# A change to a kernel

A Trainium2 kernel in raw Bass. Each change is traced through the code before it is run; then its result is given, and at the end why.

## The inputs

From the reference program:

~~~python
kernel_name = 'mk_metaformer_d1_conv_nhwc512_r4_04e763'
~~~

The reference program's inputs, by name, type and shape:

~~~text
x: float32 [4, 32, 49, 128]
L0_conv_Wq: float32 [128, 128]
L0_conv_Wk: float32 [128, 128]
L0_conv_Wv: float32 [128, 128]
L0_conv_Wp: float32 [128, 128]
L0_conv_bp: float32 [128]
L0_conv_wq: float32 []
L0_conv_wk: float32 []
L0_conv_wv: float32 []
L0_conv_wa: float32 []
L0_conv_wp: float32 []
L0_ffn_Wg: float32 [128, 8]
L0_ffn_W1: float32 [8, 128, 512]
L0_ffn_b1: float32 [8, 512]
L0_ffn_W2: float32 [8, 512, 128]
L0_ffn_b2: float32 [8, 128]
~~~

## The kernel

This version passes the check below. Parts that the changes do not touch are left out, as marked.

~~~python
from contextlib import ExitStack
import concourse.bass as bass
from concourse import mybir
ALU = mybir.AluOpType
ACT = mybir.ActivationFunctionType
AX = mybir.AxisListType
F32 = mybir.dt.float32
BF16 = mybir.dt.bfloat16
F32R = mybir.dt.float32r
I32 = mybir.dt.int32
F16 = mybir.dt.float16
class Steps:
# ... lines 13 to 20 left out
def metaformer_block(nc, x, Wq, Wk, Wv, Wp, bp, lif_w, Wg, W1, b1, W2, b2, out):
    T, B, N, C = x.shape
    TB = T * B
    E, _, HID = W1.shape
    HB = HID // 128
    HEADS = 8
    D = C // HEADS
# ... lines 28 to 30 left out
    TOK = TB * N
    TILES = TOK // 128
    R = 7
    G = TILES // R
    SB = 8
    BLOCKS = TB // SB
    BC = SB * N
    LAG = 3
# ... lines 39 to 41 left out
    W = R * 128
    GATE_CUTS = [0, 7, 15, 23, 30, 36, 39, 42, 45, TILES]
    GR = max(b - a for a, b in zip(GATE_CUTS, GATE_CUTS[1:]))
    BT = BLOCKS // T
    CHOOSE_FROM = 11
    SHARE1_AT = 10
# ... lines 48 to 50 left out
    ROWS = 256
    SENDING = 5
    HALVES = ROWS // 128
    CAP = TOK + ROWS
    PIECES = 2 * TOK // ROWS + E - 1
    PIECES += -PIECES % 4
    PAYLOAD = C + 2
    SKIPPED = 2.0 ** 20
    COUNTS = -(-TOK // ROWS)
    assert 2 * TOK % ROWS == 0
# ... lines 61 to 66 stand in the diff
    GATES = len(GATED)
    def tiles(phase, g):
        return GATED[g] if phase else (R * g, R * g + R)
# ... lines 70 to 74 left out
    def sent_until(g):
        return 16 * 2 * sum(GATED[i][1] - GATED[i][0] for i in range(g % SENDING, g, SENDING))
# ... lines 77 to 79 left out
    norm2_slot = {g: norm2_block(g) + LAG + 1 for g in range(GATES)}
    END = max(norm2_slot.values()) + 2
    share1_slot = {}
# ... lines 83 to 88 stand in the diff
        return [g for g in range(GATES) if norm2_slot[g] + behind == slot]
# ... lines 90 to 108 left out
    norm_rank = {x: i for i, x in enumerate(norm_order)}
    item_rank, ring = {}, {}
    for s in range(-1, END):
# ... lines 112 to 117 stand in the diff
            return ctx.enter_context(nc.sbuf_tensor(name, shape, dt))
# ... lines 119 to 125 stand in the diff
        spikes = [sb(f"spikes{i}", [128, 3, SB, NPAD], BF16) for i in range(2)]
        H_all = sb("H_all", [128, 3, 4, SB, N])
        H = [H_all[:, i] for i in range(3)]
# ... lines 129 to 136 left out
        VY = sb("VY", [128, BT, BC])
# ... lines 138 to 141 left out
        identf = sb("identf", [128, 128])
# ... lines 143 to 160 left out
        W2_s = sb("W2_s", [128, E, HB, C])
        b1r = sb("b1r", [E * HB, 128])
        b1c = sb("b1c", [128, E * HB])
        b2b = sb("b2b", [128, E, C])
        rank = sb("rank", [128, E])
        score = sb("score", [128, TILES, 2])
        XG = [sb(f"XG{i}", [128, GR, PAYLOAD]) for i in range(SENDING)]
        w1_high = [sb(f"w1_high{i}", [128, HID], F32R) for i in range(2)]
        w1_low = [sb(f"w1_low{i}", [128, HID], F32R) for i in range(2)]
        rows_high = [sb(f"rows_high{i}", [128, ROWS], F32R) for i in range(2)]
        rows_low = [sb(f"rows_low{i}", [128, ROWS], F32R) for i in range(2)]
        pad_rows = sb("pad_rows", [128, HALVES, PAYLOAD])
# ... lines 173 to 178 left out
        before = sb("before", [128, 128], BF16)
        all_ones = sb("all_ones", [128, 128], BF16)
        filled = sb("filled", [128, E])
        place = [sb(f"place{i}", [128, 2, GR], I32) for i in range(SENDING)]
        upto = sb("upto", [128, E, E])
        region = sb("region", [128, E])
        counts_at = sb("counts_at", [128, COUNTS])
        piece_no = sb("piece_no", [128, PIECES])
        count1 = sb("count1", [128, 5, E])
        piece_rank = sb("piece_rank", [128, PIECES])
        piece_f = sb("piece_f", [128, 2, PIECES])
        piece_expert = sb("piece_expert", [128, PIECES], I32)
        piece_start = sb("piece_start", [128, PIECES], I32)
        region_end = sb("region_end", [128, E], I32)
        rows_in = [sb(f"rows_in{i}", [128, HALVES, PAYLOAD]) for i in range(DEEP)]
# ... lines 194 to 211 stand in the diff
        by_token = nc.dram_tensor("by_token", (2 * TOK, C), F32, kind="Internal").ap()
# ... lines 213 to 215 left out
        ffn_in = sem("ffn_in")
        w1_in = sem("w1_in")
# ... lines 218 to 223 left out
        w_turned = sem("w_turned")
# ... lines 225 to 230 left out
        token_ready = sem("token_ready")
        xn_ready = sem("xn_ready")
        xt_turned = sem("xt_turned")
        ring_done = sem("ring_done")
        ring_copied = sem("ring_copied")
# ... lines 236 to 241 left out
        y_copied = sem("y_copied")
# ... lines 243 to 248 left out
        osp_ready = sem("osp_ready")
        osp_turned = sem("osp_turned")
        res_added = sem("res_added")
# ... lines 252 to 257 stand in the diff
        share1_ready = sem("share1_ready")
# ... lines 259 to 262 left out
        first_ready = sem("first_ready")
        filled_ready = sem("filled_ready")
        ranked = sem("ranked")
        place_ready = sem("place_ready")
        scattered = [sem(f"scattered{i}") for i in range(SENDING)]
        region_ready = sem("region_ready")
        pieces_ready = sem("pieces_ready")
        padded = sem("padded")
        piece_in = [sem(f"piece_in{i}") for i in range(DEEP)]
        piece_read = sem("piece_read")
        piece_turned = sem("piece_turned")
        piece_copied = sem("piece_copied")
        w1_set = sem("w1_set")
        w2_set = sem("w2_set")
        up_done = sem("up_done")
        gelu_done = sem("gelu_done")
        down_done = sem("down_done")
        rows_ready = sem("rows_ready")
        rows_taken = sem("rows_taken")
        rows_sent = [sem(f"rows_sent{i}") for i in range(DEEP)]
# ... lines 283 to 288 left out
        def _(sp):
# ... lines 290 to 302 left out
            sp.wait_ge(rows_padded, 16)
            def reshape_y(i):
                block = y_rows[i * YROWS:i * YROWS + YROWS, :]
                sp.wait_ge(y_copied, i + 1)
                with nc.allow_non_contiguous_dma(reason="a channel's tokens of one image"):
                    sp.dma_start(block[0:BC, :].rearrange("r c -> (r c)").rearrange("(b c n) -> c b n", b=SB, n=N),
                                 y_cols[i % 2][:]).then_inc(y_out[i % 2], 16)
                sp.wait_ge(y_out[i % 2], 16 * (i // 2 + 1))
# ... lines 311 to 338 stand in the diff
            for g in range(G):
                sp.dma_start(shares[g], by_token_v[:, R * g:R * g + R]).then_inc(shares_in[g], 16)
            for g in range(G):
                sp.wait_ge(out_ready, g + 1)
                sp.dma_start(out_v[:, R * g:R * g + R, :], X[:, R * g:R * g + R, :]).then_inc(stored, 16)
            sp.wait_ge(stored, 16 * G)
        @block.gpsimd
        def _(pool):
# ... lines 347 to 376 left out
            pool.memset(chosen[:], 0.0).then_inc(consts, 1)
# ... lines 378 to 398 stand in the diff
                pool.sem_inc(rows_taken, 1)
                for a in range(HALVES):
# ... lines 401 to 406 stand in the diff
            with nc.allow_non_contiguous_dma(reason="a column of biases"):
                for i, w in enumerate((Wq, Wk, Wv, Wp)):
# ... lines 409 to 419 left out
            def normalise(phase, g):
# ... lines 421 to 423 left out
                elif g >= SENDING:
                    act.wait_ge(scattered[g % SENDING], sent_until(g))
                k0, k1 = tiles(phase, g)
                for n in range(k0, k1):
                    dst = XG[g % SENDING][:, n - k0, 0:C] if phase else XN[:, n - k0, :]
                    m = nc.scalar.activation(dst, X[:, n, :], ACT.Identity, scale=ln[:, phase, 5, n:n + 1],
                                             bias=ln[:, phase, 1, n:n + 1])
                m.then_inc(xn_ready, 1)
            def copy_item(item):
# ... lines 433 to 439 stand in the diff
                                         ACT.Copy).then_inc(ring_copied, 1)
                    return
                slot = b + (LAG if w == 3 else 0)
# ... lines 443 to 469 left out
            def copy_y(i):
# ... lines 471 to 473 left out
                nc.scalar.activation(y_cols[i % 2][:].rearrange("p b n -> p (b n)"), PS[:, Y_BANK, 0:BC],
                                     ACT.Copy, scale=D ** -0.5).then_inc(y_copied, 1)
            def gate_exponents():
# ... lines 477 to 483 stand in the diff
                    act.wait_ge(w_turned, 1)
                    nc.scalar.activation(wT[:].rearrange("p a c -> p (a c)"), PS[:, 0, :],
                                         ACT.Copy).then_inc(w_ready, 1)
# ... lines 487 to 489 left out
                for it in ring[slot][0][:1]:
                    copy_item(it)
                if 1 <= slot <= BLOCKS:
# ... lines 493 to 537 stand in the diff
                for r in range(R):
                    n = R * g + r
                    m = nc.scalar.activation(shares[g][:, r, 1, :], shares[g][:, r, 1, :], ACT.Copy,
# ... lines 541 to 543 left out
        def _(v):
# ... lines 545 to 548 left out
            def chain(ins):
                steps.wait(do(ins))
# ... lines 551 to 559 left out
                    norm_mark["sum"] = do(v.tensor_tensor(l[:, 0, :], s[:, 1, :], s[:, 4, :], ALU.add))
# ... lines 561 to 703 left out
                    gate_mark["place"] = do(v.tensor_tensor(
                        t, small[:, 0:n, :], filled[:].unsqueeze(1).to_broadcast([128, n, E]), ALU.add))
# ... lines 706 to 731 left out
            def gate_stage(slot, point):
                for g in gate_group(slot, 1):
                    rank_rows(g, point)
                for g in range(G):
                    if slot == share1_slot[g] and point == SHARE1_AT:
# ... lines 737 to 742 stand in the diff
                for stage in range(6):
# ... lines 744 to 774 left out
            def split_wp():
# ... lines 776 to 778 left out
                chain(v.tensor_tensor(wres[:, 0, :], WpT, wpT[:, 0, :], ALU.subtract))
                chain(v.tensor_copy(wpT[:, 1, :], wres[:, 0, :]))
# ... lines 781 to 786 stand in the diff
            prepare_states()
            v.wait_ge(consts, NCONST)
# ... lines 789 to 794 stand in the diff
                    h, cur = H[slot % 3], slice(lo, hi)
                    last = ("qkv", 3, slot - LAG, 0) if slot >= LAG else ("qkv", 2, slot, 0)
                    v.wait_ge(ring_copied, item_rank[last] + 1)
# ... lines 798 to 830 left out
                    if slot >= LAG:
# ... lines 832 to 835 left out
                        if slot >= BLOCKS:
                            v.wait_ge(osp_ready, ob + 1)
# ... lines 838 to 843 left out
                    split_wp()
# ... lines 845 to 920 stand in the diff
                rows = X[:, R * g:R * g + R, :]
# ... lines 922 to 927 left out
                v.tensor_tensor(rows, rows, shares[g][:, :, 1, :], ALU.add).then_inc(out_ready, 1)
        @block.tensor
        def _(pe):
# ... lines 931 to 934 left out
            m.then_inc(w_turned, 1)
            pe.matmul(PS[:, GATE_BANK, 0:E], ones[:], Wg_s[:], start=True, stop=True).then_inc(wg_summed, 1)
            pe.wait_ge(w_ready, 1)
# ... lines 938 to 945 stand in the diff
                    k0, k1 = (k - first for k in turn_cuts(w, b)[c])
                    pe.wait_ge(xn_ready, norm_rank[w, b] + 1)
                    for r in range(k0, k1):
                        m = pe.transpose(bank[:, (r - k0) * 128:(r - k0) * 128 + 128], XN[:, r, :], identf[:])
                    m.then_inc(ring_done, 1)
                    if item == last_turn(w, b):
                        pe.wait_ge(ring_done, n + 1)
# ... lines 953 to 987 left out
            def query(i):
                pe.wait_ge(kv_masked, i + 1)
                if i:
                    pe.wait_ge(y_copied, i)
# ... lines 992 to 995 left out
            def turn_out(g):
# ... lines 997 to 1002 stand in the diff
# ... lines 1003 to 1006 left out
            def logits1(g):
                pe.wait_ge(wg_split, 1)
# ... lines 1009 to 1014 stand in the diff
# ... lines 1015 to 1017 left out
                m.then_inc(share1_done, 1)
# ... lines 1019 to 1031 left out
            def count_before(g):
# ... lines 1033 to 1035 left out
                for r in range(n):
# ... lines 1037 to 1042 stand in the diff
                for phase, g in norms(slot):
# ... lines 1044 to 1050 left out
                if 1 <= slot <= BLOCKS:
                    key_value(slot - 1)
# ... lines 1053 to 1105 stand in the diff
_INS = ["x", "L0_conv_Wq", "L0_conv_Wk", "L0_conv_Wv", "L0_conv_Wp", "L0_conv_bp", "lif_w", "L0_ffn_Wg",
# ... lines 1107 to 1124 left out
~~~

## The check

Each version is built for the chip and then run in the instruction-level simulator with its race detector on. The run must end, and the outputs must be finite and agree with the reference within bounds. A version can fail by a data race, a semaphore race, a deadlock, NaN or inf, wrong values, a read of memory that it has not written, or a refusal by the build. The simulator fills memory that was never written with NaN and refuses most reads of bytes that still belong to an earlier tile.

## Change 1, to the kernel above

~~~diff
--- before.py
+++ after.py
@@ -61,6 +61,20 @@
     AHEAD = 2
     DEEP = 4
     assert PIECES % DEEP == 0
+    EARLY_GATES = 4
+    EARLY = -(-(2 * 128 * GATE_CUTS[EARLY_GATES] - E * (ROWS - 1)) // ROWS)
+    B1_SLOT = 4
+    W1_FROM = 11
+    PAD_AT = 15
+    STEP_AT = {(16, 20): 0, (17, 9): 1, (17, 15): 2, (17, 21): 3, (18, 9): 4, (18, 15): 5, (18, 21): 6,
+               (19, 9): 7, (19, 15): 8, (19, 21): 9}
+    ONE_BANK = 12
+    def turn_bank(j):
+        return 7 if j >= ONE_BANK and j % 2 else 0
+    def down_bank(j):
+        return 6 if j >= ONE_BANK and j % 2 else 1
+    def steps_in(slot):
+        return [k for (at, point), k in STEP_AT.items() if at == slot]
     x_v = x.rearrange("t b n c -> (t b n) c").rearrange("(k p) c -> p k c", p=128)
     out_v = out.rearrange("t b n c -> (t b n) c").rearrange("(k p) c -> p k c", p=128)
     GATED = list(zip(GATE_CUTS[:-1], GATE_CUTS[1:]))
@@ -83,6 +97,7 @@
     for g in range(G):
         share1_slot[g] = min(s for s in range(END) if s > norm1_slot[g] and s not in share1_slot.values()
                              and s not in norm2_slot.values())
+    assert B1_SLOT not in share1_slot.values() and B1_SLOT not in norm2_slot.values()
     assert all(share1_slot[(GATED[g][1] - 1) // R] < norm2_slot[g] for g in range(GATES))
     assert all(norm2_slot[g] < norm2_slot[g + 1] for g in range(GATES - 1))
     def gate_group(slot, behind):
@@ -112,6 +127,11 @@
         ring[s] = ring_items(s)
         for it in ring[s][0] + ring[s][1]:
             item_rank[it] = len(item_rank)
+    RING, KVT_BANK, KV_BANK, Y_BANK, GATE_BANK, OUT_BANK, UP_BANK = 0, 2, 3, 5, 6, 7, 2
+    slot_items = {s: sum(len(ring[i][0] + ring[i][1]) for i in range(-1, s)) for s in range(-1, END)}
+    TAIL_ITEMS = [item_rank[it] for s in range(BLOCKS, END) for it in ring[s][0] + ring[s][1]]
+    def ring_bank(n):
+        return OUT_BANK if n in TAIL_ITEMS else RING + n % 2
     ctx = ExitStack()
     with ctx:
         def sb(name, shape, dt=F32):
@@ -119,7 +139,6 @@
         def sem(name):
             return ctx.enter_context(nc.semaphore(name))
         PS = ctx.enter_context(nc.psum_tensor("PS", [128, 8, 512], F32))
-        RING, KVT_BANK, KV_BANK, Y_BANK, GATE_BANK, OUT_BANK = 0, 2, 3, 5, 6, 7
         X = sb("X", [128, TILES, C])
         XN = sb("XN", [128, R, C])
         xT = sb("xT", [128, TOK])
@@ -194,18 +213,20 @@
         target = [sb(f"target{i}", [128, HALVES], I32) for i in range(DEEP)]
         lneps1 = sb("lneps1", [128, 1])
         lneps2 = sb("lneps2", [128, 1])
-        gelu_first = sb("gelu_first", [128, 1])
+        done256 = sb("done256", [128, E + 1])
+        early_upto = sb("early_upto", [128, E])
         hid = [sb(f"hid{i}", [128, HB, ROWS]) for i in range(2)]
         w2_now = [sb(f"w2_now{i}", [128, HB * C])[:] for i in range(2)]
         rows_out = [osp[:].bitcast(F32)[:, i * ROWS:(i + 1) * ROWS].rearrange("p (a c) -> p a c", a=HALVES)
                     for i in range(DEEP)]
-        spare = VY[:].rearrange("p n b -> p (n b)")
+        spare = xT[:, E * HID:TOK]
         passed = spare[:, 0:2 * PIECES * E].rearrange("p (k j e) -> p k j e", k=2, e=E)
         tally = spare[:, 2 * PIECES * E:2 * PIECES * E + E * COUNTS].rearrange("p (e m) -> p e m", e=E)
-        W1_s = H_all[:].rearrange("p i w s n -> p (i w s n)")[:, 0:E * HID].rearrange("p (e h) -> p e h", e=E)
+        W1_s = xT[:, 0:E * HID].rearrange("p (e h) -> p e h", e=E)
+        spare_h = H_all[:].rearrange("p i w s n -> p (i w s n)")
         y_rows = nc.dram_tensor("y_rows", (BLOCKS * YROWS, C), F16, kind="Internal").ap()
         shares = ([xT[:, i * 2 * W:(i + 1) * 2 * W] for i in range(3)]
-                  + [W1_s.rearrange("p e h -> p (e h)")[:, i * 2 * W:(i + 1) * 2 * W] for i in range(2)]
+                  + [spare_h[:, i * 2 * W:(i + 1) * 2 * W] for i in range(2)]
                   + [W2_s[:].rearrange("p e b c -> p (e b c)")[:, i * 2 * W:(i + 1) * 2 * W] for i in range(2)])
         shares = [a.rearrange("p (n k c) -> p n k c", k=2, c=C) for a in shares]
         by_expert = nc.dram_tensor("by_expert", (E * CAP + ROWS, PAYLOAD), F32, kind="Internal").ap()
@@ -252,6 +273,8 @@
         logits_done = sem("logits_done")
         gate_in = sem("gate_in")
         gate_scaled = sem("gate_scaled")
+        b1_turned = sem("b1_turned")
+        b1_copied = sem("b1_copied")
         wg_summed = sem("wg_summed")
         wg_split = sem("wg_split")
         share1_done = sem("share1_done")
@@ -311,28 +334,46 @@
                 if i >= 2:
                     sp.wait_ge(hy_used, i - 1)
                 sp.dma_start_transpose(y_turned[i % 2][:], block).then_inc(y_back[i % 2], 16)
-            for i in range(BLOCKS):
+            def load_w1(part):
+                last = (E * HID - 1) // BC
+                sp.wait_ge(ring_done, item_rank["qkv", 2, last, 0] + 1)
+                sp.wait_ge(share1_done, (E * HID - 1) // W + 1)
+                sp.dma_start(W1_s[:, 2 * part:2 * part + 2], W1[2 * part:2 * part + 2].rearrange("e c h -> c e h")
+                             ).then_inc(w1_in, 16)
+            def fetch(j):
+                start = sp.value_load(piece_start[0:1, j:j + 1], min_val=0, max_val=E * CAP)
+                sp.wait_ge(piece_read, j + 1)
+                sp.dma_start(rows_in[j % DEEP][:], by_expert[bass.ds(start, ROWS), :]
+                             .rearrange("(p a) c -> p a c", a=HALVES)).then_inc(piece_in[j % DEEP], 16)
+            def scattered_until(groups):
+                for i in range(SENDING):
+                    last = max((g for g in range(groups) if g % SENDING == i), default=None)
+                    if last is not None:
+                        sp.wait_ge(scattered[i], sent_until(last + SENDING))
+            for i in range(BLOCKS - 1):
                 reshape_y(i)
-            sp.wait_ge(osp_ready, BLOCKS)
-            sp.dma_start(W1_s, W1.rearrange("e c h -> c e h")).then_inc(w1_in, 16)
+                if 0 <= i - W1_FROM < 4:
+                    load_w1(i - W1_FROM)
+            sp.wait_ge(pieces_ready, 1)
+            scattered_until(EARLY_GATES)
+            for j in range(DEEP):
+                fetch(j)
+            reshape_y(BLOCKS - 1)
+            for j in range(DEEP, PAD_AT):
+                fetch(j)
             sp.wait_ge(region_ready, 1)
             pad_src = pad_rows[:]
             for e in range(E // 2):
                 end = sp.value_load(region_end[0:1, e:e + 1], min_val=e * CAP, max_val=e * CAP + TOK)
                 sp.dma_start(by_expert[bass.ds(end, ROWS), :].rearrange("(p a) c -> p a c", a=HALVES),
                              pad_src).then_inc(padded, 16)
-            sp.wait_ge(pieces_ready, 1)
-            first_starts = [sp.value_load(piece_start[0:1, j:j + 1], min_val=0, max_val=E * CAP) for j in range(DEEP)]
+            for j in range(PAD_AT, EARLY):
+                fetch(j)
+            sp.wait_ge(pieces_ready, 2)
             sp.wait_ge(padded, 16 * (E + 1))
-            for i in range(SENDING):
-                last = max(g for g in range(GATES) if g % SENDING == i)
-                sp.wait_ge(scattered[i], sent_until(last + SENDING))
-            for j in range(PIECES):
-                start = (first_starts[j] if j < DEEP else
-                         sp.value_load(piece_start[0:1, j:j + 1], min_val=0, max_val=E * CAP))
-                sp.wait_ge(piece_read, j + 1)
-                sp.dma_start(rows_in[j % DEEP][:], by_expert[bass.ds(start, ROWS), :]
-                             .rearrange("(p a) c -> p a c", a=HALVES)).then_inc(piece_in[j % DEEP], 16)
+            scattered_until(GATES)
+            for j in range(EARLY, PIECES):
+                fetch(j)
             for b in range(DEEP):
                 sp.wait_ge(rows_sent[b], 16 * HALVES * (PIECES // DEEP))
             sp.wait_ge(down_done, PIECES + AHEAD)
@@ -378,21 +419,9 @@
             m = steps.mark(pool.memset(pad_rows[:], 0.0))
             steps.wait(m)
             pool.memset(pad_rows[:, :, C:C + 1], SKIPPED).then_inc(consts, 1)
-            def scatter(g):
-                pool.wait_ge(place_ready, 2 * g + 2)
-                pool.wait_ge(first_ready, g + 1)
-                pool.wait_ge(token_ready, g + 1)
-                pool.wait_ge(xn_ready, norm_rank[1, g] + 1)
-                for r in range(GATED[g][1] - GATED[g][0]):
-                    for k in range(2):
-                        pool.indirect_dma_start(by_expert, bass.IndirectOffsetOnAxis(
-                            ap=place[g % SENDING][:, k, r:r + 1], axis=0), XG[g % SENDING][:, r, :], None).then_inc(scattered[g % SENDING], 16)
-            for slot in range(-1, END):
-                for g in gate_group(slot, 1):
-                    scatter(g)
             last_row = pool.alloc_register("last_row")
             pool.reg_mov(last_row, 2 * TOK - 1)
-            for j in range(PIECES):
+            def send(j):
                 b = j % DEEP
                 pool.wait_ge(piece_read, DEEP + j + 1)
                 pool.wait_ge(rows_ready, AHEAD + j + 1)
@@ -401,6 +430,24 @@
                     pool.indirect_dma_start(by_token, bass.IndirectOffsetOnAxis(
                         ap=target[b][:, a:a + 1], axis=0), rows_out[b][:, a, :], None,
                         bounds_check=last_row, oob_is_err=False).then_inc(rows_sent[b], 16)
+            def scatter(g, sent_at={}):
+                pool.wait_ge(place_ready, 2 * g + 2)
+                pool.wait_ge(first_ready, g + 1)
+                pool.wait_ge(token_ready, g + 1)
+                pool.wait_ge(xn_ready, norm_rank[1, g] + 1)
+                for r in range(GATED[g][1] - GATED[g][0]):
+                    if r in sent_at:
+                        send(sent_at[r])
+                    for k in range(2):
+                        pool.indirect_dma_start(by_expert, bass.IndirectOffsetOnAxis(
+                            ap=place[g % SENDING][:, k, r:r + 1], axis=0), XG[g % SENDING][:, r, :], None).then_inc(scattered[g % SENDING], 16)
+            for slot in range(-1, END):
+                for g in gate_group(slot, 1):
+                    steps_now = [k - 1 for k in steps_in(slot - 1)[-1:] + steps_in(slot)[:-1] if k]
+                    n = GATED[g][1] - GATED[g][0]
+                    scatter(g, {1 + i * (n - 1) // max(len(steps_now), 1): k for i, k in enumerate(steps_now)})
+            for j in range(max(STEP_AT.values()) - 1, PIECES):
+                send(j)
         NCONST = 13
         @block.scalar
         def _(act):
@@ -433,7 +480,7 @@
                 kind, w, b, c = item
                 n = item_rank[item]
                 act.wait_ge(ring_done, n + 1)
-                bank = PS[:, RING + n % 2, :]
+                bank = PS[:, ring_bank(n), :]
                 if kind == "turn":
                     k0, k1 = turn_cuts(w, b)[c]
                     nc.scalar.activation(xT[:, 128 * k0:128 * k1], bank[:, 0:128 * (k1 - k0)],
@@ -477,7 +524,30 @@
                 act.wait_ge(gate_scaled, 2)
                 nc.scalar.activation(below[:], below[:], ACT.Exp).then_inc(gate_exp, 1)
                 nc.scalar.activation(below2[:, 1], below2[:, 0], ACT.Exp).then_inc(gate_exp, 1)
-                nc.scalar.activation(gelu_first[:], lneps1[:], ACT.Gelu)
+            def expert_on_act(j):
+                return act.value_load(piece_expert[0:1, j:j + 1], min_val=0, max_val=E - 1)
+            def gelu(j):
+                b = j % 2
+                e = expert_on_act(j)
+                act.wait_ge(down_done, j + 1)
+                for hb in range(HB):
+                    act.wait_ge(up_done, HB * (j + AHEAD) + hb + 1)
+                    nc.scalar.activation(hid[b][:, hb, :], PS[:, UP_BANK + hb, 0:ROWS], ACT.Gelu,
+                                         bias=b1c[:, bass.ds(e * HB + hb, 1)]).then_inc(gelu_done, 1)
+            def set_w2(j):
+                b = j % 2
+                if j in (0, EARLY):
+                    act.wait_ge(pieces_ready, 2 if j else 1)
+                e = expert_on_act(j)
+                act.wait_ge(down_done, j + 1)
+                nc.scalar.activation(w2_now[b],
+                                     W2_s[:].rearrange("p e b c -> p (e b c)")[:, bass.ds(e * HB * C, HB * C)],
+                                     ACT.Copy).then_inc(w2_set, 1)
+            def piece_on_act(j):
+                if j == 0:
+                    act.wait_ge(b1_copied, 1)
+                set_w2(j)
+                gelu(j)
             for slot in range(-1, END):
                 if slot < 0:
                     spread(0, 0)
@@ -493,45 +563,34 @@
                     mask_kv(slot - 1)
                 for it in ring[slot][0][1:]:
                     copy_item(it)
+                late_steps = steps_in(slot) if slot > BLOCKS else []
+                for k in late_steps[:1]:
+                    piece_on_act(k)
                 if slot >= 0:
                     for x_ in norms(slot):
                         spread(*x_)
                 if 1 <= slot <= BLOCKS:
                     copy_y(slot - 1)
+                for k in late_steps[1:2]:
+                    piece_on_act(k)
                 if slot >= 0:
                     for x_ in norms(slot):
                         normalise(*x_)
                 for it in ring[slot][1]:
                     copy_item(it)
-            act.wait_ge(region_ready, 1)
-            for e in range(E // 2, E):
-                end = act.value_load(region_end[0:1, e:e + 1], min_val=e * CAP, max_val=e * CAP + TOK)
-                act.dma_start(by_expert[bass.ds(end, ROWS), :].rearrange("(p a) c -> p a c", a=HALVES),
-                              pad_rows[:]).then_inc(padded, 16)
-            act.dma_start(by_expert[E * CAP:E * CAP + ROWS, :].rearrange("(p a) c -> p a c", a=HALVES),
-                          pad_rows[:]).then_inc(padded, 16)
+                for k in late_steps[2:] if slot > BLOCKS else steps_in(slot):
+                    piece_on_act(k)
+            for j in range(max(STEP_AT.values()) + 1, PIECES):
+                piece_on_act(j)
+                if j == PAD_AT - DEEP:
+                    act.wait_ge(region_ready, 1)
+                    for e in range(E // 2, E):
+                        end = act.value_load(region_end[0:1, e:e + 1], min_val=e * CAP, max_val=e * CAP + TOK)
+                        act.dma_start(by_expert[bass.ds(end, ROWS), :].rearrange("(p a) c -> p a c", a=HALVES),
+                                      pad_rows[:]).then_inc(padded, 16)
+                    act.dma_start(by_expert[E * CAP:E * CAP + ROWS, :].rearrange("(p a) c -> p a c", a=HALVES),
+                                  pad_rows[:]).then_inc(padded, 16)
             gate_exponents()
-            def expert_on_act(j):
-                return act.value_load(piece_expert[0:1, j:j + 1], min_val=0, max_val=E - 1)
-            def gelu(j, b):
-                e = expert_on_act(j)
-                act.wait_ge(down_done, j + 1)
-                for hb in range(HB):
-                    act.wait_ge(up_done, HB * (j + AHEAD) + hb + 1)
-                    nc.scalar.activation(hid[b][:, hb, :], PS[:, hb, 0:ROWS], ACT.Gelu,
-                                         bias=b1c[:, bass.ds(e * HB + hb, 1)]).then_inc(gelu_done, 1)
-            def set_w2(j, b):
-                e = expert_on_act(j)
-                act.wait_ge(down_done, j + 1)
-                nc.scalar.activation(w2_now[b],
-                                     W2_s[:].rearrange("p e b c -> p (e b c)")[:, bass.ds(e * HB * C, HB * C)],
-                                     ACT.Copy).then_inc(w2_set, 1)
-            act.wait_ge(pieces_ready, 1)
-            set_w2(0, 0)
-            for j in range(PIECES):
-                gelu(j, j % 2)
-                if j < PIECES - 1:
-                    set_w2(j + 1, (j + 1) % 2)
             act.wait_ge(shares_ready, 1)
             for g in range(G):
                 act.wait_ge(shares_in[g], 16)
@@ -737,6 +796,11 @@
                         first_share(g)
                 for g in gate_group(slot, 0):
                     choose(g, point - CHOOSE_FROM)
+                if (slot, point) in STEP_AT:
+                    piece_step(STEP_AT[slot, point])
+                if slot == B1_SLOT and point == SHARE1_AT:
+                    v.wait_ge(b1_turned, 1)
+                    v.tensor_copy(b1c[:], PS[:, GATE_BANK, 0:E * HB]).then_inc(b1_copied, 1)
             def first_norm():
                 v.wait_ge(x_in[0], 16)
                 row_stats(range(R))
@@ -781,6 +845,101 @@
                 chain(v.tensor_tensor(wres[:, 1, :], wres[:, 0, :], wpT[:, 1, :], ALU.subtract))
                 v.tensor_copy(wpT[:, 2, :], wres[:, 1, :]).then_inc(wp_split, 1)
                 v.wait_ge(wp_split, 1)
+            def set_up(j, b):
+                e = v.value_load(piece_expert[0:1, j:j + 1], min_val=0, max_val=E - 1)
+                w1 = W1_s.rearrange("p e h -> p (e h)")[:, bass.ds(e * HID, HID)]
+                v.wait_ge(up_done, HB * (j + 1))
+                v.tensor_copy(w1_high[b % 2][:], w1).then_inc(w1_set, 1)
+                if j >= AHEAD:
+                    rows_up(j, b)
+                v.wait_ge(w1_set, 2 * j + 1)
+                v.tensor_tensor(w1_low[b % 2][:], w1, w1_high[b % 2][:].bitcast(F32), ALU.subtract).then_inc(w1_set, 1)
+                if j >= AHEAD:
+                    rows_down(j, b)
+            def rows_up(j, b):
+                v.wait_ge(piece_turned, j + 1)
+                v.tensor_copy(rows_high[b % 2][:], PS[:, turn_bank(j), 0:ROWS]).then_inc(piece_copied, 1)
+            def rows_down(j, b):
+                v.wait_ge(piece_copied, 2 * j + 1)
+                v.tensor_tensor(rows_low[b % 2][:], PS[:, turn_bank(j), 0:ROWS], rows_high[b % 2][:].bitcast(F32),
+                                ALU.subtract).then_inc(piece_copied, 1)
+            def set_target(j, b, n):
+                v.wait_ge(piece_turned, j + 1)
+                if not (isinstance(n, int) and n == 0):
+                    v.wait_ge(rows_sent[b], 16 * HALVES * n)
+                v.scalar_tensor_tensor(target[b][:], rows_in[b][:, :, C + 1], piece_rank[:, j:j + 1],
+                                       rows_in[b][:, :, C], ALU.not_equal, ALU.add).then_inc(piece_read, 1)
+            def add_b2(j, b):
+                e = v.value_load(piece_expert[0:1, j:j + 1], min_val=0, max_val=E - 1)
+                v.wait_ge(down_done, AHEAD + j + 1)
+                b2_e = b2b[:].rearrange("p e c -> p (e c)")[:, bass.ds(e * C, C)]
+                v.tensor_tensor(rows_out[b], PS[:, down_bank(j), 0:ROWS].rearrange("p (a c) -> p a c", a=HALVES),
+                                b2_e.unsqueeze(1).to_broadcast([128, HALVES, C]), ALU.add).then_inc(rows_ready, 1)
+            def next_piece(j):
+                set_up(j + AHEAD, (j + AHEAD) % DEEP)
+                add_b2(j, j % DEEP)
+                set_target(j + AHEAD, (j + AHEAD) % DEEP, (j + AHEAD) // DEEP)
+            def piece_step(k):
+                if k == 0:
+                    v.wait_ge(w1_in, 16 * 4)
+                    for j in range(AHEAD):
+                        set_up(j, j)
+                    for j in range(AHEAD):
+                        rows_up(j, j)
+                        rows_down(j, j)
+                        set_target(j, j, 0)
+                else:
+                    next_piece(k - 1)
+            spread_to = lambda a, n: a.unsqueeze(1).to_broadcast([128, n, E])
+            def count_pieces(less):
+                chain(v.scalar_tensor_tensor(count1[:, 0], filled[:], -float(less), region[:], ALU.add, ALU.subtract))
+                chain(v.tensor_tensor(tally, counts_at[:].unsqueeze(1).to_broadcast([128, E, COUNTS]),
+                                      count1[:, 0].unsqueeze(2).to_broadcast([128, E, COUNTS]), ALU.is_lt))
+                chain(v.tensor_reduce(count1[:, 1], tally, AX.X, ALU.add))
+            def add_up(pieces_of, sums):
+                chain(v.tensor_tensor(tally[:, :, 0:E], upto[:], spread_to(pieces_of, E), ALU.mult))
+                chain(v.tensor_reduce(sums, tally[:, :, 0:E], AX.X, ALU.add))
+            def find_experts(j0, j1, sums):
+                n, cols = j1 - j0, slice(j0, j1)
+                chain(v.tensor_tensor(passed[:, 0, 0:n], piece_no[:, 0:n].unsqueeze(2).to_broadcast([128, n, E]),
+                                      spread_to(sums, n), ALU.is_ge))
+                chain(v.tensor_reduce(piece_f[:, 0, cols], passed[:, 0, 0:n], AX.X, ALU.add))
+                chain(v.tensor_scalar(piece_f[:, 0, cols], piece_f[:, 0, cols], E - 1.0, None, ALU.min))
+                do(v.tensor_scalar(piece_rank[:, cols], piece_f[:, 0, cols], -1.0, float(E), ALU.mult, ALU.add))
+                chain(v.tensor_copy(piece_expert[:, cols], piece_f[:, 0, cols]))
+            def find_starts(j0, j1, skips):
+                n, cols = j1 - j0, slice(j0, j1)
+                chain(v.tensor_tensor(passed[:, 1, 0:n], passed[:, 0, 0:n], spread_to(skips, n), ALU.mult))
+                chain(v.tensor_reduce(piece_f[:, 1, cols], passed[:, 1, 0:n], AX.X, ALU.add))
+                chain(v.scalar_tensor_tensor(piece_f[:, 1, cols], piece_no[:, 0:n], float(ROWS), piece_f[:, 1, cols],
+                                             ALU.mult, ALU.add))
+            def early_pieces():
+                count_pieces(ROWS - 1)
+                add_up(count1[:, 1], early_upto[:])
+                find_experts(0, EARLY, early_upto[:])
+                chain(v.tensor_scalar(count1[:, 3], count1[:, 1], -float(ROWS), float(CAP), ALU.mult, ALU.add))
+                find_starts(0, EARLY, count1[:, 3])
+                v.tensor_copy(piece_start[:, 0:EARLY], piece_f[:, 1, 0:EARLY]).then_inc(pieces_ready, 1)
+                v.wait_ge(pieces_ready, 1)
+            def early_rows():
+                chain(v.tensor_scalar(early_upto[:], early_upto[:], float(EARLY), float(ROWS), ALU.min, ALU.mult))
+                do(v.memset(done256[:, E:E + 1], 0.0))
+                do(v.tensor_copy(done256[:, 0:1], early_upto[:, 0:1]))
+                chain(v.tensor_tensor(done256[:, 1:E], early_upto[:, 1:E], early_upto[:, 0:E - 1], ALU.subtract))
+            def later_pieces():
+                do(v.tensor_scalar(count1[:, 2], count1[:, 1], float(ROWS), None, ALU.mult))
+                chain(v.scalar_tensor_tensor(count1[:, 4], done256[:, 0:E], -1.0 / ROWS, count1[:, 1], ALU.mult, ALU.add))
+                add_up(count1[:, 4], count1[:, 0])
+                find_experts(EARLY, PIECES, count1[:, 0])
+            def later_starts():
+                cols = slice(EARLY, PIECES)
+                chain(v.scalar_tensor_tensor(count1[:, 3], done256[:, 1:E + 1], float(CAP), count1[:, 2], ALU.add,
+                                             ALU.subtract))
+                find_starts(EARLY, PIECES, count1[:, 3])
+                chain(v.tensor_scalar(piece_f[:, 1, cols], piece_f[:, 1, cols], done256[:, 0:1], None, ALU.add))
+                v.tensor_scalar(piece_start[:, cols], piece_f[:, 1, cols], float(E * CAP), None,
+                                ALU.min).then_inc(pieces_ready, 1)
+                v.wait_ge(pieces_ready, 2)
             v.sem_inc(piece_read, DEEP)
             v.sem_inc(rows_ready, AHEAD)
             first_norm()
@@ -789,6 +948,8 @@
             chain(v.tensor_copy(filled[:], region[:]))
             split_wg()
             for slot in range(END):
+                if slot == BLOCKS:
+                    early_pieces()
                 if slot < SLOTS:
                     lo = 0 if slot < BLOCKS else 3
                     hi = 4 if slot >= LAG else 3
@@ -845,76 +1006,20 @@
             v.wait_ge(filled_ready, GATES)
             chain(v.tensor_copy(region_end[:], filled[:]))
             v.sem_inc(region_ready, 1)
-            spread_to = lambda a, n: a.unsqueeze(1).to_broadcast([128, n, E])
-            chain(v.tensor_tensor(count1[:, 0], filled[:], region[:], ALU.subtract))
-            chain(v.tensor_tensor(tally, counts_at[:].unsqueeze(1).to_broadcast([128, E, COUNTS]),
-                                  count1[:, 0].unsqueeze(2).to_broadcast([128, E, COUNTS]), ALU.is_lt))
-            chain(v.tensor_reduce(count1[:, 1], tally, AX.X, ALU.add))
-            chain(v.tensor_tensor(tally[:, :, 0:E], upto[:], spread_to(count1[:, 1], E), ALU.mult))
-            chain(v.tensor_reduce(count1[:, 2], tally[:, :, 0:E], AX.X, ALU.add))
-            chain(v.tensor_scalar(count1[:, 3], count1[:, 1], -float(ROWS), float(CAP), ALU.mult, ALU.add))
-            chain(v.tensor_tensor(passed[:, 0], piece_no[:].unsqueeze(2).to_broadcast([128, PIECES, E]),
-                                  spread_to(count1[:, 2], PIECES), ALU.is_ge))
-            chain(v.tensor_reduce(piece_f[:, 0], passed[:, 0], AX.X, ALU.add))
-            chain(v.tensor_scalar(piece_f[:, 0], piece_f[:, 0], E - 1.0, None, ALU.min))
-            chain(v.tensor_scalar(piece_rank[:], piece_f[:, 0], -1.0, float(E), ALU.mult, ALU.add))
-            chain(v.tensor_copy(piece_expert[:], piece_f[:, 0]))
-            chain(v.tensor_tensor(passed[:, 1], passed[:, 0], spread_to(count1[:, 3], PIECES), ALU.mult))
-            chain(v.tensor_reduce(piece_f[:, 1], passed[:, 1], AX.X, ALU.add))
-            chain(v.scalar_tensor_tensor(piece_f[:, 1], piece_no[:], float(ROWS), piece_f[:, 1], ALU.mult, ALU.add))
-            chain(v.tensor_scalar(piece_start[:], piece_f[:, 1], float(E * CAP), None, ALU.min))
-            v.wait_ge(ffn_in, 16 * 3)
-            v.wait_ge(w_turned, 2)
-            v.wait_ge(w1_in, 16)
-            v.tensor_copy(b1c[:], PS[:, 1, 0:E * HB]).then_inc(pieces_ready, 1)
-            v.wait_ge(pieces_ready, 1)
+            step = max(STEP_AT.values())
+            piece_step(step + 1)
+            count_pieces(0)
+            early_rows()
+            piece_step(step + 2)
+            later_pieces()
+            piece_step(step + 3)
+            later_starts()
             v.tensor_tensor(below[:], below[:], bc(ln[:, 1, 5, :]), ALU.mult).then_inc(gate_scaled, 1)
             v.tensor_tensor(below2[:, 0], below2[:, 0], ln[:, 1, 5, :], ALU.mult).then_inc(gate_scaled, 1)
-            def set_up(j, b):
-                e = v.value_load(piece_expert[0:1, j:j + 1], min_val=0, max_val=E - 1)
-                w1 = W1_s.rearrange("p e h -> p (e h)")[:, bass.ds(e * HID, HID)]
-                v.wait_ge(up_done, HB * (j + 1))
-                v.tensor_copy(w1_high[b % 2][:], w1).then_inc(w1_set, 1)
-                if j >= AHEAD:
-                    rows_up(j, b)
-                v.wait_ge(w1_set, 2 * j + 1)
-                v.tensor_tensor(w1_low[b % 2][:], w1, w1_high[b % 2][:].bitcast(F32), ALU.subtract).then_inc(w1_set, 1)
-                if j >= AHEAD:
-                    rows_down(j, b)
-            def rows_up(j, b):
-                v.wait_ge(piece_turned, j + 1)
-                v.tensor_copy(rows_high[b % 2][:], PS[:, 6 + b % 2, 0:ROWS]).then_inc(piece_copied, 1)
-            def rows_down(j, b):
-                v.wait_ge(piece_copied, 2 * j + 1)
-                v.tensor_tensor(rows_low[b % 2][:], PS[:, 6 + b % 2, 0:ROWS], rows_high[b % 2][:].bitcast(F32),
-                                ALU.subtract).then_inc(piece_copied, 1)
-            def set_target(j, b, n):
-                v.wait_ge(piece_turned, j + 1)
-                if not (isinstance(n, int) and n == 0):
-                    v.wait_ge(rows_sent[b], 16 * HALVES * n)
-                v.scalar_tensor_tensor(target[b][:], rows_in[b][:, :, C + 1], piece_rank[:, j:j + 1],
-                                       rows_in[b][:, :, C], ALU.not_equal, ALU.add).then_inc(piece_read, 1)
-            def add_b2(j, b):
-                e = v.value_load(piece_expert[0:1, j:j + 1], min_val=0, max_val=E - 1)
-                v.wait_ge(down_done, AHEAD + j + 1)
-                b2_e = b2b[:].rearrange("p e c -> p (e c)")[:, bass.ds(e * C, C)]
-                v.tensor_tensor(rows_out[b], PS[:, 4 + b % 2, 0:ROWS].rearrange("p (a c) -> p a c", a=HALVES),
-                                b2_e.unsqueeze(1).to_broadcast([128, HALVES, C]), ALU.add).then_inc(rows_ready, 1)
-            def next_piece(j, b, n):
-                b2, n2 = (b + AHEAD) % DEEP, n + (b + AHEAD) // DEEP
-                set_up(j + AHEAD, b2)
-                add_b2(j, b)
-                set_target(j + AHEAD, b2, n2)
-            for j in range(AHEAD):
-                set_up(j, j)
-            for j in range(AHEAD):
-                rows_up(j, j)
-                rows_down(j, j)
-                set_target(j, j, 0)
-            for j in range(PIECES - AHEAD):
-                next_piece(j, j % DEEP, j // DEEP)
-            for b in range(DEEP - AHEAD, DEEP):
-                add_b2(PIECES - DEEP + b, b)
+            for k in range(step + 4, PIECES - AHEAD + 1):
+                piece_step(k)
+            for j in range(PIECES - AHEAD, PIECES):
+                add_b2(j, j % DEEP)
             gate_shares()
             for g in range(G):
                 v.wait_ge(shares_in[g], 16)
@@ -938,8 +1043,11 @@
             def ring_item(item):
                 kind, w, b, c = item
                 n = item_rank[item]
-                bank = PS[:, RING + n % 2, :]
-                if n >= 2:
+                bank = PS[:, ring_bank(n), :]
+                if n in TAIL_ITEMS:
+                    pe.wait_ge(ring_copied, n)
+                    pe.wait_ge(res_added, sum(norm2_slot[i] <= b + LAG - 1 for i in range(GATES)))
+                elif n >= 2:
                     pe.wait_ge(ring_copied, n - 1)
                 if kind == "turn":
                     first = tiles(w, b)[0]
@@ -997,6 +1105,9 @@
                 pe.wait_ge(osp_ready, norm2_block(g) + 1)
                 if g:
                     pe.wait_ge(res_added, g)
+                tail = [n for n in TAIL_ITEMS if n < slot_items[norm2_slot[g]]]
+                if tail:
+                    pe.wait_ge(ring_copied, max(tail) + 1)
                 k0, k1 = GATED[g]
                 for k in range(k0, k1):
                     m = pe.transpose(PS[:, OUT_BANK, :].bitcast(BF16)[:, (k - k0) * 128:(k - k0) * 128 + 128],
@@ -1009,6 +1120,8 @@
                 pe.wait_ge(ring_copied, item_rank[last_turn(0, g)] + 1)
                 if g:
                     pe.wait_ge(share1_ready, g)
+                if share1_slot[g] > B1_SLOT:
+                    pe.wait_ge(b1_copied, 1)
                 ranked_groups = sum(norm2_slot[i] < share1_slot[g] for i in range(GATES))
                 if ranked_groups:
                     pe.wait_ge(filled_ready, ranked_groups)
@@ -1037,6 +1150,53 @@
                     m = pe.matmul(small[:, r + 1:n + 1, :], all_ones[:],
                                   chosen[:, r:r + 1, :].to_broadcast([128, n - r, E]), start=False, stop=(r == n - 1))
                 m.then_inc(ranked, 1)
+            def turn_piece(j, b, n):
+                pe.wait_ge(piece_in[b], 16 * (n + 1))
+                if j:
+                    pe.wait_ge(piece_copied, 2 * (j - 1 if j <= ONE_BANK else j - 2) + 2)
+                else:
+                    pe.wait_ge(ring_copied, min(TAIL_ITEMS))
+                if j == ONE_BANK + 1:
+                    pe.wait_ge(res_added, GATES)
+                    pe.wait_ge(ring_copied, len(item_rank))
+                for a in range(HALVES):
+                    m = pe.transpose(PS[:, turn_bank(j), a * 128:a * 128 + 128], rows_in[b][:, a, 0:C], identf[:])
+                m.then_inc(piece_turned, 1)
+            def up(j, b):
+                pe.wait_ge(piece_copied, 2 * j + 2)
+                if j:
+                    pe.wait_ge(gelu_done, HB * j)
+                else:
+                    pe.wait_ge(y_copied, BLOCKS)
+                for hb in range(HB):
+                    cols = slice(hb * 128, hb * 128 + 128)
+                    high, low = w1_high[b % 2][:, cols], w1_low[b % 2][:, cols]
+                    rows, rows_l = rows_high[b % 2][:], rows_low[b % 2][:]
+                    pe.matmul(PS[:, UP_BANK + hb, 0:ROWS], high, rows, start=True, stop=False)
+                    pe.matmul(PS[:, UP_BANK + hb, 0:ROWS], high, rows_l, start=False, stop=False)
+                    pe.matmul(PS[:, UP_BANK + hb, 0:ROWS], low, rows, start=False, stop=True).then_inc(up_done, 1)
+            def down(j, b, last=False):
+                if last:
+                    pe.wait_ge(gelu_done, HB * (j + 1))
+                pe.wait_ge(rows_ready, j + 2 if j <= ONE_BANK else j + 1)
+                if j == ONE_BANK + 1:
+                    pe.wait_ge(filled_ready, GATES)
+                for a in range(HALVES):
+                    for hb in range(HB):
+                        m = pe.matmul(PS[:, down_bank(j), a * 128:a * 128 + 128], hid[b % 2][:, hb, a * 128:a * 128 + 128],
+                                      w2_now[b % 2][:, hb * C:hb * C + C], start=(hb == 0), stop=(hb == HB - 1))
+                m.then_inc(down_done, 1)
+            def next_products(j):
+                turn_piece(j + AHEAD, (j + AHEAD) % DEEP, (j + AHEAD) // DEEP)
+                up(j + 1, (j + 1) % DEEP)
+                down(j, j % DEEP)
+            def piece_products(k):
+                if k == 0:
+                    turn_piece(0, 0, 0)
+                    turn_piece(1, 1, 0)
+                    up(0, 0)
+                else:
+                    next_products(k - 1)
             pe.sem_inc(up_done, AHEAD * HB)
             pe.sem_inc(down_done, AHEAD)
             for slot in range(-1, END):
@@ -1053,53 +1213,27 @@
                 for g in range(G):
                     if slot == share1_slot[g]:
                         logits1(g)
+                if slot == B1_SLOT:
+                    pe.wait_ge(ffn_in, 16 * 3)
+                    pe.wait_ge(share1_ready, sum(at < B1_SLOT for at in share1_slot.values()))
+                    pe.transpose(PS[:, GATE_BANK, 0:E * HB], b1r[:], identf[0:E * HB, 0:E * HB]).then_inc(b1_turned, 1)
                 for g in gate_group(slot, 0):
                     logits(g)
                 for it in ring[slot][0][first:]:
                     ring_item(it)
                 if 1 <= slot <= BLOCKS:
                     query(slot - 1)
+                late_steps = steps_in(slot)
+                for k in late_steps[:-1]:
+                    piece_products(k)
                 for it in ring[slot][1]:
                     ring_item(it)
+                for k in late_steps[-1:]:
+                    piece_products(k)
                 for g in gate_group(slot, 0):
                     count_before(g)
-            pe.wait_ge(ffn_in, 16 * 3)
-            pe.wait_ge(ring_copied, len(item_rank))
-            pe.transpose(PS[:, 1, 0:E * HB], b1r[:], identf[0:E * HB, 0:E * HB]).then_inc(w_turned, 1)
-            def turn_piece(j, b, n):
-                pe.wait_ge(piece_in[b], 16 * (n + 1))
-                for a in range(HALVES):
-                    m = pe.transpose(PS[:, 6 + b % 2, a * 128:a * 128 + 128], rows_in[b][:, a, 0:C], identf[:])
-                m.then_inc(piece_turned, 1)
-            def up(j, b):
-                pe.wait_ge(piece_copied, 2 * j + 2)
-                if j:
-                    pe.wait_ge(gelu_done, HB * j)
-                for hb in range(HB):
-                    cols = slice(hb * 128, hb * 128 + 128)
-                    high, low = w1_high[b % 2][:, cols], w1_low[b % 2][:, cols]
-                    rows, rows_l = rows_high[b % 2][:], rows_low[b % 2][:]
-                    pe.matmul(PS[:, hb, 0:ROWS], high, rows, start=True, stop=False)
-                    pe.matmul(PS[:, hb, 0:ROWS], high, rows_l, start=False, stop=False)
-                    pe.matmul(PS[:, hb, 0:ROWS], low, rows, start=False, stop=True).then_inc(up_done, 1)
-            def down(j, b, last=False):
-                if last:
-                    pe.wait_ge(gelu_done, HB * (j + 1))
-                pe.wait_ge(rows_ready, j + 1)
-                for a in range(HALVES):
-                    for hb in range(HB):
-                        m = pe.matmul(PS[:, 4 + b % 2, a * 128:a * 128 + 128], hid[b % 2][:, hb, a * 128:a * 128 + 128],
-                                      w2_now[b % 2][:, hb * C:hb * C + C], start=(hb == 0), stop=(hb == HB - 1))
-                m.then_inc(down_done, 1)
-            turn_piece(0, 0, 0)
-            turn_piece(1, 1, 0)
-            up(0, 0)
-            def next_products(j, b, n):
-                turn_piece(j + AHEAD, (b + AHEAD) % DEEP, n + (b + AHEAD) // DEEP)
-                up(j + 1, (b + 1) % DEEP)
-                down(j, b)
-            for j in range(PIECES - AHEAD):
-                next_products(j, j % DEEP, j // DEEP)
+            for k in range(max(STEP_AT.values()) + 1, PIECES - AHEAD + 1):
+                piece_products(k)
             up(PIECES - 1, DEEP - 1)
             down(PIECES - 2, DEEP - 2)
             down(PIECES - 1, DEEP - 1, last=True)
~~~

### Trace

1. The diff, hunk by hunk.
 - Constants: `EARLY_GATES`, `EARLY`, `STEP_AT`, `ONE_BANK`, `turn_bank`, `down_bank`, `steps_in`.
 - `B1_SLOT` assert; `UP_BANK`, `slot_items`, `TAIL_ITEMS`, `ring_bank` (tail ring items go to PSUM bank 7).
 - Buffers: `gelu_first` removed, `done256` and `early_upto` added; `W1_s` and `spare` move into `xT`; two `shares` stay in `H_all`.
 - Semaphores: `b1_turned`, `b1_copied`.
 - SP: `load_w1` in four parts, `fetch`, `scattered_until`, early and later fetches.
 - Pool: `send` split out and interleaved into `scatter` by a dict `sent_at`.
 - ACT: `piece_on_act` inside slots; pad DMAs moved later.
 - DVE: `piece_step`, two-stage piece tables, b1 copy from bank 6.
 - PE: tail waits, b1 transpose, piece products inside slots.

2. Sizes. `shares` has 7 entries, so G = 7, and R = 7 gives TILES = 49 and TOK = 6272. `load_w1` has four parts of two experts, so E = 8. Parts are issued at i = 11..14 in `range(BLOCKS - 1)`, so BLOCKS is at least 16. `early_pieces()` at `slot == BLOCKS` must precede step 0 at slot 16, so BLOCKS = 16. Hence TB = 128, N = 49, BC = 392. PIECES = 49 + 7 = 56, a multiple of 4. EARLY = ceil((7680 - 2040)/256) = 23.

3. Gate slots. The body of `norm2_block` is left out; `norm2_slot = norm2_block(g) + LAG + 1`, and a group needs the block holding its last token. Cuts 36, 39, 42, 45, 49 end in blocks 11, 12, 13, 14, 15 (e.g. 42·128 = 5376, and 5375/392 gives 13). The last five groups therefore have slots 15, 16, 17, 18, 19, and END = 21. Their sizes are 6, 3, 3, 3, 4.

4. xT reuse. Could W1 overwrite live columns? It covers 0..4095; `load_w1` waits for `item_rank["qkv", 2, last, 0]` with last = 4095//392 = 10, and for `share1_done` of 4095//896 + 1 = 5. Those are the last column readers of that span by block and by group. `spare` begins at 4096 and needs 896 + 200 = 1096 of 2176 columns. It is first written at slot 16, after the blocks over columns 4096..5191. This closes.

5. PSUM at step 0. `turn_piece(0)` uses bank 0 after `pe.wait_ge(ring_copied, min(TAIL_ITEMS))`, so every ring item in banks 0 and 1 has been copied out. `up(0)` uses banks from 2 up after `y_copied` reaches BLOCKS, behind the masked KV and the query. Tail items take bank 7 and wait on `res_added`; `turn_out` waits on the tail copies. The exact place of `turn_out` in the slot is left out.

6. Steps in steady state. PE step k does turn(k+1), up(k), down(k-1). DVE step k does `set_up(k+1)`, `add_b2(k-1)`, `set_target(k+1)`. At k = 1, `down(0)` needs `rows_ready` 2, which is the initial AHEAD. At k = 2, `down(1)` needs 3, which `add_b2(0)` gives. `gelu(1)` waits `up_done` up to 16: 8 initial plus 8. For j = 13, the first use of bank 7 waits for `res_added` of all gates, and bank 6 for `filled_ready` of all gates. No cycle appears among these three engines.

7. Pool. Is every `send(j)` issued exactly once? The dict is `{1 + i * (n - 1) // max(len(steps_now), 1): k for i, k in enumerate(steps_now)}`, where `i * (n - 1)` is divided before 1 is added.
 - Slot 17: `steps_in(16)[-1:]` = [0], dropped by `if k` ; `steps_in(17)[:-1]` = [1, 2]. `steps_now` = [0, 1], n = 3 (group 5). Keys: 1 and 1 + 2//2 = 2. Both are sent.
 - Slot 18: [3] + [4, 5] gives `steps_now` = [2, 3, 4], n = 3 (group 6). Keys: 1 + 0//3 = 1, 1 + 2//3 = 1, 1 + 4//3 = 2. The dict becomes {1: 3, 2: 4}. `send(2)` is overwritten and never issued.
 - Slot 19: `steps_now` = [5, 6, 7], n = 3. The dict becomes {1: 6, 2: 7}, and `send(5)` is lost.
 - Slot 20: `steps_now` = [8], so `send(8)` is issued, and `range(max(STEP_AT.values()) - 1, PIECES)` begins at 8 and issues it again.

8. What does a lost `send(2)` cause? Piece 2 uses b = 2. `rows_sent[2]` is incremented only by sends with j % 4 = 2: 2, 6, 10 and so on. DVE step 5 (slot 18, point 15) calls `next_piece(4)`, hence `set_target(6, 2, 1)`, which executes `v.wait_ge(rows_sent[b], 16 * HALVES * n)` = 32 on `rows_sent[2]`. With `send(2)` gone, the first send that could raise it is `send(6)`.

9. Can `send(6)` run first? It starts with `pool.wait_ge(piece_read, DEEP + j + 1)` = 11. `piece_read` starts at 4 and gains 1 per `set_target`; 11 is reached only by `set_target(6)` itself. So DVE waits for the Pool's `send(6)`, and that send waits for the DVE. The Pool also meets `send(6)` only in slot 19, after `place_ready` for group 7, which the stopped DVE must supply. The circular wait holds under any timing.

10. Does anything fail earlier? Up to DVE step 5 the Pool has issued sends 0, 1, 3 and 4. `set_target(4)` and `set_target(5)` wait on `rows_sent[0]` and `rows_sent[1]` at 32, supplied by sends 0 and 1. `fetch(6)` waits `piece_read` 7, given by `set_target(2)`, so rows for piece 6 do arrive. `scatter` itself keeps its waits. The early table at slot 16 counts groups with slots 6, 8, 11, 13, which are exactly the four that `scattered_until(EARLY_GATES)` waits for.

11. Weighing. The colliding dict keys drop `send(2)`, and the DVE stops at `set_target(6)` on every schedule. The doubled `send(8)` and the lost `send(5)` lie behind that point. Hidden lines leave small doubt about group sizes per slot, but three sends over a three-tile group collide wherever they fall. The forecast is that the run stops with instructions waiting on each other.

Verdict before the run: it deadlocks (chance of passing: 5 in 100).

### Result

The version deadlocked.

~~~text
DeadlockException: Deadlock detected!
simulate(): machine quiescent with 16 timeline(s) still parked — deadlock:
  Core 0: DVE waits for PL, PL waits for DVE.
  Core 0: DVE is stuck at I-7905 (TensorScalarPtr, kernel.py:870): rows_sent2 (Sem187) is 0 and must be >= 32. PL I-1430 (DMACopy, kernel.py:430) would add 16, but comes 7 instructions after I-1419, where PL is stuck; 25 more instructions would add to it.
  Core 0: PL is stuck at I-1419 (EventSemaphore, just before kernel.py:442): place_ready (Sem162) is 14 and must be >= 16. DVE I-7997 (TensorReduce, kernel.py:775) would add 1, but comes 45 instructions after I-7905, where DVE is stuck; 3 more instructions would add to it.
  Core 0: ACT is stuck at I-13212 (F
~~~

## Trying a fix

Step 7 found the fault: with three sends over three rows, equal keys drop `send(2)` in slot 18 and `send(5)` in slot 19, so `rows_sent2` stays 0 against DVE's 32 while Pool waits for `place_ready` 16. The repair spreads keys distinctly and also removes step 7's second `send(8)`.

~~~diff
--- before.py
+++ after.py
@@ -431,4 +431,5 @@
                         ap=target[b][:, a:a + 1], axis=0), rows_out[b][:, a, :], None,
                         bounds_check=last_row, oob_is_err=False).then_inc(rows_sent[b], 16)
+            issued = set()
             def scatter(g, sent_at={}):
                 pool.wait_ge(place_ready, 2 * g + 2)
@@ -446,6 +447,8 @@
                     steps_now = [k - 1 for k in steps_in(slot - 1)[-1:] + steps_in(slot)[:-1] if k]
                     n = GATED[g][1] - GATED[g][0]
-                    scatter(g, {1 + i * (n - 1) // max(len(steps_now), 1): k for i, k in enumerate(steps_now)})
-            for j in range(max(STEP_AT.values()) - 1, PIECES):
+                    assert len(steps_now) <= n
+                    scatter(g, {i * n // max(len(steps_now), 1): k for i, k in enumerate(steps_now)})
+                    issued.update(steps_now)
+            for j in sorted(set(range(PIECES)) - issued):
                 send(j)
         NCONST = 13
~~~

Three sends over three rows now take keys 0, 1, 2; two take 0, 1; one takes 0. Sends 0 to 8 are issued once in order, and the tail issues only the rest. `send(2)` needs rows from step 3, before DVE's wait in step 5. The new risk is a send ahead of a group's first row, yet no early step appears to need that group's scatter. A fault behind the old stop, in the later piece tables or bank changes, remains possible. Chance of passing: 72 in 100.

The patched version passed the check.

The run confirms that the patched version, which was not run on a chip, ends with right values. The patch cures the fault: each send is issued once. Its distinct keys and the `issued` set were tested only together, so neither is proven alone. The first send of such a group now stands before the group's first row instead of after it.

## Why change 1 failed

The deciding rule is Python's: a dict comprehension that yields equal keys keeps only the last value, here while the kernel is being built, so a dropped send leaves no instruction behind. Before the change nothing could be dropped, since one plain loop over `range(PIECES)` followed all the scatters. A chip would likely hang in the same way (inferred, not run): the Trainium skill's page "Debugging Trainium Hangs" names unsatisfiable semaphore waits as a cause of hangs.

The trace in hindsight. The forecast was right. Steps 7 to 9 decided it, and they hold: their keys and both waits recount correctly. Step 4's "the last column readers of that span" and step 10's "exactly the four" rest on left-out lines; slot numbers in step 3 rest partly on the hidden `norm2_block`, and the message agrees with them. The lost `send(5)` and doubled `send(8)` were real second faults; the failing run stopped before either, and the patched version has neither.

To carry over. When work is scheduled through a dict whose keys come from an integer division, expand the keys for every group size and number of items that occur, and confirm that each item is issued exactly once, including where the tail loop starts.
